# A change to a kernel

A Trainium2 kernel in Tile for eight cores. Each change is traced through the code before it is run; then its result is given, and at the end why.

## The inputs

From the reference program:

~~~python
kernel_name = 'mk_decoder_postln_d1_seqx_r8_0d24fe'
~~~

The reference program's inputs, by name, type and shape, before any split over the cores:

~~~text
x: bfloat16 [16, 100, 128]
ctx_1024: bfloat16 [16, 1444, 128]
L0_attn_Wh: bfloat16 [128, 128]
L0_attn_bh: bfloat16 [128]
L0_attn_Wq: bfloat16 [128, 128]
L0_attn_bq: bfloat16 [128]
L0_attn_Wk: bfloat16 [128, 128]
L0_attn_bk: bfloat16 [128]
L0_attn_Wv: bfloat16 [128, 128]
L0_attn_bv: bfloat16 [128]
L0_attn_beta: bfloat16 [128]
L0_attn_ln_w: bfloat16 [128]
L0_attn_ln_b: bfloat16 [128]
L0_attn_Wo: bfloat16 [128, 128]
L0_attn_bo: bfloat16 [128]
L0_xattn_qln_g: bfloat16 [128]
L0_xattn_qln_b: bfloat16 [128]
L0_xattn_kvln_g: bfloat16 [128]
L0_xattn_kvln_b: bfloat16 [128]
L0_xattn_Wq: bfloat16 [128, 128]
L0_xattn_Wk: bfloat16 [128, 128]
L0_xattn_Wv: bfloat16 [128, 128]
L0_xattn_Wg: bfloat16 [128, 128]
L0_xattn_bg: bfloat16 [128]
L0_xattn_Wo: bfloat16 [128, 128]
L0_ffn_Wr: bfloat16 [128, 8]
L0_ffn_Wg: bfloat16 [8, 128, 512]
L0_ffn_Wu: bfloat16 [8, 128, 512]
L0_ffn_Wd: bfloat16 [8, 512, 128]
~~~

## The kernel

This version passes the check below.

~~~python
import math
import numpy as np
import ml_dtypes
import concourse.tile as tile
from concourse import bass, mybir
N_CORES = 8
NB = 2
NQ = 100
C = 128
NH = 16
KEYS = 1444
NT = 11
REM = KEYS - NT * 128
NE = 8
HID = 512
EPS = 1e-5
NEG = -3e38
HALF = 8 * NQ
DEPTH_SCALE = 1.0 / math.sqrt(12)
F32 = mybir.dt.float32
BF16 = mybir.dt.bfloat16
ALU = mybir.AluOpType
ACT = mybir.ActivationFunctionType
I32 = mybir.dt.int32
DEN_LO, DEN_HI = 1e-25, 1e30
C_ID = 0
C_M144 = 128
C_HM = C_M144 + 144
C_END = C_HM + 4
def _consts():
    a = np.zeros((128, C_END), np.float32)
    a[:, C_ID:C_ID + 128] = np.eye(128)
    j = np.arange(128)
    a[:, C_M144:C_M144 + 128] = (j[:, None] % NH) == (j[None, :] % NH)
    a[:, C_M144 + 128:C_M144 + 144] = (j[:, None] % NH) == np.arange(NH)[None, :]
    for i in range(4):
        a[:, C_HM + i] = ((j % 32) // 8) == i
    return a.astype(ml_dtypes.bfloat16)
def input_shard_spec():
    ax = ("core_a", "core_b", "hbm")
    return {"x": (ax, None, None), "ctx_1024": (ax, None, None)}
def kernel(tc, ins, outs):
    nc = tc.nc
    x, ctx, out = ins["x"], ins["ctx_1024"], outs[0]
    V, S, G, T = nc.vector, nc.scalar, nc.gpsimd, nc.tensor
    consts_d = nc.inline_tensor(_consts())
    from contextlib import ExitStack
    with ExitStack() as es:
        cp = es.enter_context(tc.sbuf_pool(name="cp", bufs=1))
        wk = es.enter_context(tc.sbuf_pool(name="wk", bufs=2))
        pp = es.enter_context(tc.sbuf_pool(name="pp", bufs=4))
        ps = es.enter_context(tc.psum_pool(name="ps", bufs=2))
        def row(name):
            return ins[name][:].unsqueeze(0)
        def col(name):
            return ins[name][:].unsqueeze(1)
        xs = cp.tile([NQ, NB, C], BF16, name="xs")
        nc.sync.dma_start(out=xs[:], in_=x[:, :, :].rearrange("b n c -> n b c"))
        cst = cp.tile([128, C_END], BF16, name="cst")
        S.dma_start(out=cst[:], in_=consts_d[:])
        ident = cst[:, C_ID:C_ID + 128]
        m144 = cst[:, C_M144:C_M144 + 144]
        hmask = cst[:, C_HM:C_HM + 4]
        brow = cp.tile([1, 7, 128], BF16, name="brow")
        BK, BQ, BV, BH, BETA, BO, BG = range(7)
        for i, nm in ((BK, "attn_bk"), (BV, "attn_bv"), (BQ, "attn_bq"), (BH, "attn_bh"), (BETA, "attn_beta")):
            G.dma_start(out=brow[:, i, :], in_=row("L0_" + nm))
        wkvh = cp.tile([128, 3, 128], BF16, name="wkvh")
        wq = cp.tile([128, 128], BF16, name="wq")
        xw = cp.tile([128, 5, 128], BF16, name="xw")
        XQ, XK, XV, XG, XO = range(5)
        cx = cp.tile([128, 23, C], BF16, name="cx")
        wo = cp.tile([128, 128], BF16, name="wo")
        lnw_b = cp.tile([NQ, 128], BF16, name="lnw_b")
        lnb_b = cp.tile([NQ, 128], BF16, name="lnb_b")
        lncol = cp.tile([128, 4], BF16, name="lncol")
        def load_ctx(b, t0, n, eng):
            s0 = 12 * b + t0
            eng.dma_start(out=cx[:, s0:s0 + n, :],
                          in_=ctx[b, 128 * t0:128 * (t0 + n), :].rearrange("(p t) d -> p t d", t=n))
        V.memset(cx[:, 11, :], 0.0)
        nc.sync.dma_start(out=wkvh[:, 0, :], in_=ins["L0_attn_Wk"][:, :])
        nc.sync.dma_start(out=wkvh[:, 1, :], in_=ins["L0_attn_Wv"][:, :])
        nc.sync.dma_start(out=wq[:], in_=ins["L0_attn_Wq"][:, :])
        load_ctx(0, 0, 4, nc.sync)
        nc.sync.dma_start(out=wkvh[:, 2, :], in_=ins["L0_attn_Wh"][:, :])
        nc.sync.dma_start(out=lnw_b[:], in_=ins["L0_attn_ln_w"][:].partition_broadcast(NQ))
        nc.sync.dma_start(out=lnb_b[:], in_=ins["L0_attn_ln_b"][:].partition_broadcast(NQ))
        nc.sync.dma_start(out=xw[:, XK, :], in_=ins["L0_xattn_Wk"][:, :])
        nc.sync.dma_start(out=wo[:], in_=ins["L0_attn_Wo"][:, :])
        nc.sync.dma_start(out=xw[:, XQ, :], in_=ins["L0_xattn_Wq"][:, :])
        nc.sync.dma_start(out=xw[:, XV, :], in_=ins["L0_xattn_Wv"][:, :])
        G.dma_start(out=brow[:, BO, :], in_=row("L0_attn_bo"))
        for i, nm in enumerate(["kvln_g", "kvln_b", "qln_g", "qln_b"]):
            G.dma_start(out=lncol[:, i:i + 1], in_=col("L0_xattn_" + nm))
        G.dma_start(out=brow[:, BG, :], in_=row("L0_xattn_bg"))
        load_ctx(0, 4, 7, nc.sync)
        nc.sync.dma_start(out=xw[:, XG, :], in_=ins["L0_xattn_Wg"][:, :])
        nc.sync.dma_start(out=xw[:, XO, :], in_=ins["L0_xattn_Wo"][:, :])
        nc.sync.dma_start(out=cx[0:REM, 11, :], in_=ctx[0, 128 * NT:KEYS, :])
        nc.sync.dma_start(out=cx[64:64 + REM, 11, :], in_=ctx[1, 128 * NT:KEYS, :])
        load_ctx(1, 0, 11, nc.sync)
        wr = cp.tile([128, NE], BF16, name="wr")
        nc.sync.dma_start(out=wr[:], in_=ins["L0_ffn_Wr"][:, :])
        wg = cp.tile([128, NE, HID], BF16, name="wg")
        wu = cp.tile([128, NE, HID], BF16, name="wu")
        wd = cp.tile([128, NE, HID], BF16, name="wd")
        for h in range(2):
            e = slice(4 * h, 4 * h + 4)
            nc.sync.dma_start(out=wg[:, e, :], in_=ins["L0_ffn_Wg"][e].rearrange("e c h -> c e h"))
            nc.sync.dma_start(out=wu[:, e, :], in_=ins["L0_ffn_Wu"][e].rearrange("e c h -> c e h"))
            nc.sync.dma_start(out=wd[:, e, :].rearrange("p e (t c) -> p e t c", t=4),
                              in_=ins["L0_ffn_Wd"][e].rearrange("e (p t) c -> p e t c", t=4))
        ones = cp.tile([1, 2 * NQ], BF16, name="ones")
        V.memset(ones[:], 1.0)
        vo = cp.tile([NQ, NB, 144], BF16, name="vo")
        V.memset(vo[:, :, 128:144], 1.0)
        tw = cp.tile([1, 4], F32, name="tw")
        S.activation(tw[:, 0:1], ones[:, 0:1], ACT.Sigmoid)
        vext = cp.tile([128, 24, NH, 9], BF16, name="vext")
        V.memset(vext[:, 0:11, :, 8], 1.0)
        V.memset(vext[:, 12:23, :, 8], 1.0)
        for s_, k0 in ((11, 0), (23, 64)):
            G.memset(vext[:, s_, :, :], 0.0)
            G.memset(vext[k0:k0 + REM, s_, :, 8], 1.0)
        xhT = cp.tile([128, 23, 128], BF16, name="xhT")
        neghalf = cp.tile([128, 4], F32, name="neghalf")
        V.memset(neghalf[:], -0.5)
        epsc = cp.tile([128, 2], F32, name="epsc")
        V.memset(epsc[:, 0:1], EPS)
        V.memset(epsc[:, 1:2], EPS * EPS / (1.0 + EPS))
        Pb = [cp.tile([128, HALF + 28], BF16, name="P%d" % i) for i in range(4)]
        for i in range(4):
            G.memset(Pb[i][:, HALF:HALF + 28], 0.0)
        def psm(nm="mm", shape=(128, 512), dt=F32):
            return ps.tile(list(shape), dt, name=nm, tag="mm", bufs=2)
        def psp(nm="pp", shape=(128, 512), dt=F32):
            return ps.tile(list(shape), dt, name=nm, tag="pp", bufs=1)
        def pss():
            return ps.tile([128, 2, 512], F32, name="ss", tag="ss")
        def bn(src, nm):
            st = wk.tile([NQ, 6], F32, name="st" + nm)
            mv = wk.tile([NQ, 2], F32, name="mv" + nm)
            V.bn_stats(st[:], src)
            V.bn_aggr(mv[:], st[:])
            return mv
        def rsqrt(dst, var, eps):
            p, n = var.shape[0], var.shape[1]
            ve = wk.tile([128, 4], F32, name="ve")
            G.tensor_scalar_add(ve[0:p, 0:n], var, eps)
            G.tensor_tensor(out=dst, in0=ve[0:p, 0:n], in1=neghalf[0:p, 0:n], op=ALU.pow)
        xT = cp.tile([128, NB, NQ], BF16, name="xT")
        ks = cp.tile([NQ, NB, 128], BF16, name="ks")
        qT = cp.tile([128, NB, NQ], BF16, name="qT")
        hw = cp.tile([NQ, NB, 128], F32, name="hw")
        hb = cp.tile([NQ, NB, 128], F32, name="hb")
        hmf = cp.tile([128, 4], F32, name="hmf")
        wkm = cp.tile([128, 4, 128], BF16, name="wkm")
        A = cp.tile([128, 4, 512], BF16, name="A")
        wT = cp.tile([128, 3, 128], BF16, name="wT")
        lnf = cp.tile([128, 4], F32, name="lnf")
        Us = [[cp.tile([128, 400], BF16, name="U%d%d" % (b, g)) for g in range(4)] for b in range(NB)]
        x1s = [cp.tile([NQ, 128], F32, name="x1_%d" % b) for b in range(NB)]
        gates = [cp.tile([NQ, 128], F32, name="gate%d" % b) for b in range(NB)]
        x2s = [cp.tile([NQ, 128], F32, name="x2_%d" % b) for b in range(NB)]
        x2bs = [cp.tile([NQ, 128], BF16, name="x2b_%d" % b) for b in range(NB)]
        x2Ts = [cp.tile([128, NQ], BF16, name="x2T_%d" % b) for b in range(NB)]
        xcs = [cp.tile([128, NE, NQ], BF16, name="xc_%d" % b) for b in range(NB)]
        cws = [cp.tile([NQ, NE], F32, name="cw_%d" % b) for b in range(NB)]
        D = {}
        def phase_a(b):
            xb = xs[:, b, :]
            p2 = psm()
            T.matmul(p2[:, 0:144], lhsT=ks[:, b, :], rhs=vo[:, b, :], start=True, stop=True)
            M = wk.tile([128, 144], BF16, name="M")
            V.tensor_mul(M[:], p2[:, 0:144], m144)
            yield "kv"
            p3 = psm()
            T.matmul(p3[0:NQ, 0:144], lhsT=qT[:, b, :], rhs=M[:], start=True, stop=True)
            yield "num"
            r = wk.tile([NQ, 16], F32, name="rden")
            V.reciprocal(r[:], p3[0:NQ, 128:144])
            at = wk.tile([NQ, 128], F32, name="at")
            V.tensor_mul(at[:].rearrange("p (m h) -> p m h", h=NH),
                         p3[0:NQ, 0:128].rearrange("p (m h) -> p m h", h=NH),
                         r[:].unsqueeze(1).to_broadcast([NQ, 8, NH]))
            mv = bn(at[:], "a")
            rs = wk.tile([NQ, 1], F32, name="rsa")
            rsqrt(rs[:], mv[:, 1:2], EPS)
            yield "stat"
            if b:
                yield
            V.scalar_tensor_tensor(at[:], in0=at[:], scalar=mv[:, 0:1], in1=hw[:, b, :],
                                   op0=ALU.subtract, op1=ALU.mult)
            yield "stt"
            gt = wk.tile([NQ, 128], BF16, name="gt")
            V.scalar_tensor_tensor(gt[:], in0=at[:], scalar=rs[:], in1=hb[:, b, :], op0=ALU.mult, op1=ALU.add)
            yield "gt"
            p4 = psm()
            T.matmul(p4[0:NQ, 0:128], lhsT=ones[:, 0:NQ], rhs=brow[:, BO, :], start=True, stop=False)
            pg = psm("gTp", (128, NQ), BF16)
            T.transpose(pg[:], gt[:], ident[0:NQ, 0:NQ])
            yield "T"
            gT = wk.tile([128, NQ], BF16, name="gT")
            V.tensor_copy(gT[:], pg[:])
            yield "gT"
            T.matmul(p4[0:NQ, 0:128], lhsT=gT[:], rhs=wo[:], start=False, stop=True)
            yield "wo"
            y = wk.tile([NQ, 128], F32, name="ya")
            V.scalar_tensor_tensor(y[:], in0=p4[0:NQ, 0:128], scalar=0.0, in1=xb, op0=ALU.max, op1=ALU.add)
            yield from phase_a2(b, y)
        def phase_a2(b, y):
            mv = bn(y[:], "b")
            r2 = wk.tile([NQ, 2], F32, name="r2")
            rsqrt(r2[:, 0:1], mv[:, 1:2], EPS * EPS / (1.0 + EPS))
            yield "stat2"
            if b:
                yield
            z = wk.tile([NQ, 128], BF16, name="z")
            V.tensor_scalar(z[:], y[:], mv[:, 0:1], r2[:, 0:1], op0=ALU.subtract, op1=ALU.mult)
            yield "z"
            pz = psm("zTp", (128, NQ), BF16)
            T.transpose(pz[:], z[:], ident[0:NQ, 0:NQ])
            yield "zT"
            qn = wk.tile([128, NQ], BF16, name="qn")
            V.tensor_scalar(qn[:], pz[:], lnf[:, 2:3], lnf[:, 3:4], op0=ALU.mult, op1=ALU.add)
            D["a", b] = (y, mv, r2, qn)
            yield "qn"
        def make_u(b):
            qn = D["a", b][3]
            ups = []
            for g in range(4):
                up = psm()[:] if g < 2 or b else pss()[:, 0, :] if g == 2 else psp()[:]
                for i in range(4):
                    T.matmul(up[:, NQ * i:NQ * i + NQ], lhsT=A[:, g, 128 * i:128 * i + 128], rhs=qn[:],
                             start=True, stop=True)
                    if b and (4 * g + i) % 3 == 2 and i < 3:
                        yield
                if b == 0 and g % 2 == 0:
                    S.copy(out=Us[b][g][:], in_=up[:, 0:400])
                else:
                    V.tensor_copy(Us[b][g][:], up[:, 0:400])
                if b == 0 or g == 2:
                    yield
        def phase_b(b):
            y, mv, r2, qn = D["a", b]
            p6 = psm()
            T.matmul(p6[0:NQ, 0:128], lhsT=ones[:, 0:NQ], rhs=brow[:, BG, :], start=True, stop=False)
            T.matmul(p6[0:NQ, 0:128], lhsT=qn[:], rhs=wT[:, 1, :], start=False, stop=True)
            yield
            S.activation(gates[b][:], p6[0:NQ, 0:128], ACT.Tanh, scale=0.5)
            for _ in range(5):
                yield
            rsqrt(r2[:, 1:2], mv[:, 1:2], EPS)
            G.tensor_scalar(x1s[b][:], y[:], mv[:, 0:1], r2[:, 1:2], op0=ALU.subtract, op1=ALU.mult)
            G.tensor_scalar(gates[b][:], gates[b][:], 1.0, 0.5, op0=ALU.add, op1=ALU.mult)
            yield
        groups = {0: (0, 2), 6: (2, 2), 1: (4, 4), 2: (8, 4), 3: (12, 4), 4: (16, 4), 5: (20, 3)}
        def pbn(gi, t):
            t0, n = groups[gi]
            if t == 0:
                D["p", gi] = (wk.tile([128, 4, 6], F32, name="cst6"), wk.tile([128, 4, 2], F32, name="cmv", bufs=3),
                              wk.tile([128, 4], F32, name="crs", bufs=3))
            if t < n:
                V.bn_stats(D["p", gi][0][:, t, :], cx[:, t0 + t, :])
        def paggr(gi):
            t0, n = groups[gi]
            st, mv, rs = D["p", gi]
            for t in range(n):
                V.bn_aggr(mv[:, t, :], st[:, t, :])
            rsqrt(rs[:, 0:n], mv[:, 0:n, 1], EPS)
        def pnorm(gi, ts, eng):
            t0, n = groups[gi]
            st, mv, rs = D["p", gi]
            if ("xh", gi) not in D:
                D["xh", gi] = wk.tile([128, 4, 128], BF16, name="xh")
            xh = D["xh", gi]
            for t in ts:
                if t < n:
                    eng.tensor_scalar(xh[:, t, :], cx[:, t0 + t, :], mv[:, t, 0:1], rs[:, t:t + 1],
                                      op0=ALU.subtract, op1=ALU.mult)
        def ptrans(gi):
            t0, n = groups[gi]
            pt = psp("xhTp", (128, 4, 128), BF16)
            for t in range(n):
                T.transpose(pt[:, t, :], D["xh", gi][:, t, :], ident)
                if t == n - 1:
                    V.tensor_scalar(xhT[:, t0:t0 + n, :], pt[:, 0:n, :], lnf[:, 0:1], lnf[:, 1:2],
                                    op0=ALU.mult, op1=ALU.add)
                    if gi == 2:
                        V.memset(xhT[:, 11, REM:64], 0.0)
                        V.memset(xhT[:, 11, 64 + REM:128], 0.0)
                yield
        def vproj(gi):
            t0, n = groups[gi]
            pv = psp()
            for t in range(n):
                T.matmul(pv[:, 128 * t:128 * t + 128], lhsT=xhT[:, t0 + t, :], rhs=wT[:, 0, :], start=True, stop=True)
                if t < n - 1:
                    yield
            m = 3 if gi == 2 else n
            V.tensor_copy(vext[:, t0:t0 + m, :, 0:8],
                          pv[:, 0:128 * m].rearrange("p (t h e) -> p t h e", h=NH, e=8))
            if gi == 2:
                for s_, k0 in ((11, 0), (23, 64)):
                    V.tensor_copy(vext[k0:k0 + REM, s_, :, 0:8],
                                  pv[k0:k0 + REM, 384:512].rearrange("p (h e) -> p h e", e=8))
            yield
        SC = 1.0 / math.sqrt(8.0)
        def score(k, slot, half, parts):
            P = Pb[k % 4]
            sp = pss()
            for g2 in range(2):
                for (b, k0, kn) in parts:
                    T.matmul(sp[k0:k0 + kn, g2, 0:400], lhsT=xhT[:, slot, k0:k0 + kn],
                             rhs=Us[b][2 * half + g2][:], start=True, stop=True, tile_position=(0, k0))
            S.activation(P[:, 0:HALF].rearrange("p (g c) -> p g c", g=2), sp[:, :, 0:400], ACT.Exp, scale=SC)
        def apply(k, slot, half, parts):
            P = Pb[k % 4]
            for (b, k0, kn) in parts:
                vs = 23 if k0 else slot
                for h in range(8):
                    hh = 8 * half + h
                    T.matmul(acc[:, b, 9 * hh:9 * hh + 9], lhsT=P[:, NQ * h:NQ * h + 128],
                             rhs=vext[:, vs, hh, :], start=(k == 0 and h == 0),
                             stop=(slot == (11 if b == 0 else 22)), skip_group_check=True)
        def layernorm(y, dsts):
            mv = bn(y, "c")
            rs = wk.tile([NQ, 1], F32, name="rsc")
            rsqrt(rs[:], mv[:, 1:2], EPS)
            yield 2
            for d in dsts:
                V.tensor_scalar(d, y, mv[:, 0:1], rs[:], op0=ALU.subtract, op1=ALU.mult)
        def psa(nm="ch", shape=(128, 512), dt=F32):
            return ps.tile(list(shape), dt, name=nm, tag="acc", bufs=1)
        acs = cp.tile([NQ, NB, 144], F32, name="acs")
        okt = cp.tile([NQ, NB, NH], BF16, name="okt")
        okc = cp.tile([128, 1], BF16, name="okc")
        V.memset(okc[:], 1.0)
        okr = cp.tile([1, 1], I32, name="okr")
        chy = [cp.tile([NQ, 128], F32, name="chy%d" % b) for b in range(NB)]
        chm = [cp.tile([NQ, 2], F32, name="chm%d" % b) for b in range(NB)]
        chr_ = [cp.tile([NQ, 1], F32, name="chr%d" % b) for b in range(NB)]
        def safe(b):
            den = acs[:, b, 8::9]
            lo = wk.tile([NQ, NH], F32, name="lo")
            V.tensor_scalar(lo[:], den, DEN_LO, None, op0=ALU.is_ge)
            V.scalar_tensor_tensor(okt[:, b, :], in0=den, scalar=DEN_HI, in1=lo[:], op0=ALU.is_le, op1=ALU.mult)
        def exact(b):
            ua = wk.tile([128, NH, NQ], BF16, name="ua", bufs=1)
            for g in range(4):
                V.tensor_copy(ua[:, 4 * g:4 * g + 4, :].rearrange("c h q -> c (h q)"), Us[b][g][:])
            r0 = 64 * b
            with tc.For_i(0, NH) as h:
                us = wk.tile([128, NQ], BF16, name="us", bufs=1)
                V.tensor_copy(us[:], ua[:, bass.ds(h, 1), :].rearrange("c o q -> c (o q)"))
                sc = wk.tile([NQ, 12, 128], F32, name="sc", bufs=1)
                pr = wk.tile([NQ, 12, 128], BF16, name="pr", bufs=1)
                V.memset(sc[:, 11, :], NEG)
                for n, (s0, c0, cn, d0) in enumerate(((12 * b, 0, 512, 0), (12 * b + 4, 0, 512, 512),
                                                     (12 * b + 8, 0, 384, 1024), (11, r0, REM, 1408 + r0))):
                    st = psa("sx") if n % 2 else psp("sx")
                    T.matmul(st[0:NQ, 0:cn], lhsT=us[:],
                             rhs=xhT[:].rearrange("c t k -> c (t k)")[:, 128 * s0 + c0:128 * s0 + c0 + cn],
                             start=True, stop=True)
                    V.tensor_copy(sc[:].rearrange("q t k -> q (t k)")[:, d0:d0 + cn], st[0:NQ, 0:cn])
                nm = wk.tile([NQ, 1], F32, name="nmax", bufs=1)
                V.tensor_reduce(out=nm[:], in_=sc[:], op=ALU.max, axis=mybir.AxisListType.XY)
                V.tensor_scalar_mul(nm[:], nm[:], -SC)
                S.activation(pr[:], sc[:], ACT.Exp, scale=SC, bias=nm[:])
                pT = wk.tile([128, 12, NQ], BF16, name="pT", bufs=1)
                ve = wk.tile([128, 12, 9], BF16, name="vec", bufs=1)
                V.tensor_copy(ve[:], vext[:, 12 * b:12 * b + 12, bass.ds(h, 1), :].rearrange("k t o e -> k t (o e)"))
                for c in range(3):
                    pt = psp("pTp", (128, 4, NQ), BF16)
                    for t in range(4):
                        T.transpose(pt[:, t, :], pr[:, 4 * c + t, :], ident[0:NQ, 0:NQ])
                    V.tensor_copy(pT[:, 4 * c:4 * c + 4, :], pt[:])
                po = psa("pvp")
                for t in range(12):
                    T.matmul(po[0:NQ, 0:9], lhsT=pT[:, t, :], rhs=ve[:, t, :], start=(t == 0), stop=(t == 11))
                V.tensor_copy(acs[:, b, :].rearrange("q (h e) -> q h e", e=9)[:, bass.ds(h, 1), :]
                              .rearrange("q o e -> q (o e)"), po[0:NQ, 0:9])
        def post_attn(b, pst, fresh=True):
            if fresh:
                V.tensor_copy(acs[:, b, :], acc[0:NQ, b, :])
                yield
            t9 = acs[:, b, :].rearrange("q (h e) -> q h e", e=9)
            r = wk.tile([NQ, NH], F32, name="rx")
            V.reciprocal(r[:], t9[:, :, 8])
            yg = wk.tile([NQ, NH, 8], F32, name="yg")
            V.tensor_mul(yg[:], t9[:, :, 0:8], r[:].unsqueeze(2).to_broadcast([NQ, NH, 8]))
            yb = wk.tile([NQ, 128], BF16, name="yb")
            V.tensor_mul(yb[:], yg[:].rearrange("q h e -> q (h e)"), gates[b][:])
            yield
            py = pst("yTp", (128, NQ), BF16)
            T.transpose(py[:], yb[:], ident[0:NQ, 0:NQ])
            yT = wk.tile([128, NQ], BF16, name="yT")
            V.tensor_copy(yT[:], py[:])
            yield
            po = pst("wop")
            T.matmul(po[0:NQ, 0:128], lhsT=yT[:], rhs=wT[:, 2, :], start=True, stop=True)
            y, mv, rs = chy[b], chm[b], chr_[b]
            V.tensor_add(y[:], po[0:NQ, 0:128], x1s[b][:])
            yield
            st = wk.tile([NQ, 6], F32, name="stc")
            V.bn_stats(st[:], y[:])
            V.bn_aggr(mv[:], st[:])
            rsqrt(rs[:], mv[:, 1:2], EPS)
            yield
            V.tensor_scalar(x2bs[b][:], y[:], mv[:, 0:1], rs[:], op0=ALU.subtract, op1=ALU.mult)
            yield
            px = pst("x2Tp", (128, NQ), BF16)
            T.transpose(px[:], x2bs[b][:], ident[0:NQ, 0:NQ])
            V.tensor_copy(x2Ts[b][:], px[:])
            yield
            V.tensor_scalar(x2s[b][:], y[:], mv[:, 0:1], rs[:], op0=ALU.subtract, op1=ALU.mult)
            pr = pst("lgp")
            T.matmul(pr[0:NQ, 0:NE], lhsT=x2Ts[b][:], rhs=wr[:], start=True, stop=True)
            yield
            lg = wk.tile([NQ, NE], F32, name="lg")
            V.tensor_copy(lg[:], pr[0:NQ, 0:NE])
            mx = wk.tile([NQ, 8], F32, name="mx")
            V.max(mx[:], lg[:])
            nm = wk.tile([NQ, 1], F32, name="nmx")
            V.tensor_scalar(nm[:], mx[:, 0:1], mx[:, 1:2], -0.5, op0=ALU.add, op1=ALU.mult)
            mk = wk.tile([NQ, NE], F32, name="mk")
            V.tensor_scalar(mk[:], lg[:], mx[:, 1:2], 0.5 * DEPTH_SCALE, op0=ALU.is_ge, op1=ALU.mult)
            yield
            th = wk.tile([NQ, NE], F32, name="th")
            S.activation(th[:], lg[:], ACT.Tanh, bias=nm[:])
            V.scalar_tensor_tensor(cws[b][:], in0=th[:], scalar=1.0, in1=mk[:], op0=ALU.add, op1=ALU.mult)
            yield
        def scale_x(b, pst):
            dg = wk.tile([NQ, NE, NQ], BF16, name="dg")
            for k in range(2):
                V.tensor_mul(dg[:, 4 * k:4 * k + 4, :], ident[0:NQ, 0:NQ].unsqueeze(1).to_broadcast([NQ, 4, NQ]),
                             cws[b][:, 4 * k:4 * k + 4].unsqueeze(2).to_broadcast([NQ, 4, NQ]))
                yield
            for k in range(2):
                pc = pst()
                T.matmul(pc[:, 0:400], lhsT=x2bs[b][:], rhs=dg[:, 4 * k:4 * k + 4, :].rearrange("q e n -> q (e n)"),
                         start=True, stop=True)
                V.tensor_copy(xcs[b][:, 4 * k:4 * k + 4, :].rearrange("c e n -> c (e n)"), pc[:, 0:400])
                yield
        def lagged(g):
            for n, _ in enumerate(g):
                yield
                if n == 3:
                    yield
        mine = [cp.tile([NQ, C], BF16, name="mine%d" % b) for b in range(NB)]
        class Ffn:
            def __init__(self, b, late):
                self.b, self.late, self.ps, self.h, self.s, self.c = b, late, {}, {}, {}, {}
                self.po, self.y, self.n = None, x2s[b], 0
            def g(self, e, slot):
                self.ps[e] = slot
                for t in range(4):
                    T.matmul(slot[0][:, NQ * t:NQ * t + NQ], lhsT=wg[:, e, t::4], rhs=x2Ts[self.b][:],
                             start=True, stop=True)
            def u(self, e):
                for t in range(4):
                    T.matmul(self.ps[e][1][:, NQ * t:NQ * t + NQ], lhsT=wu[:, e, t::4],
                             rhs=x2Ts[self.b][:] if e < self.late else xcs[self.b][:, e, :], start=True, stop=True)
            def gu(self, e, again=False):
                if again:
                    slot = self.ps[e]
                elif (8 * self.b + e) % 3 == 0:
                    slot = (psm()[:], psm()[:])
                else:
                    t = pss()
                    slot = (t[:, 0, :], t[:, 1, :])
                self.g(e, slot)
                self.u(e)
            def silu(self, e):
                if e not in self.s:
                    self.s[e] = wk.tile([128, 400], BF16, name="sg", bufs=6)
                S.activation(self.s[e][:], self.ps[e][0][:, 0:400], ACT.Silu)
            def mul(self, e):
                if e not in self.h:
                    self.h[e] = wk.tile([128, 400], BF16, name="hh", bufs=6)
                V.tensor_mul(self.h[e][:], self.s[e][:], self.ps[e][1][:, 0:400])
            def copy(self, e):
                if e not in self.c:
                    self.c[e] = wk.tile([128, 400], BF16, name="ub", bufs=3)
                S.copy(out=self.c[e][:], in_=self.ps[e][1][:, 0:400])
            def mul_pool(self, e):
                if e not in self.h:
                    self.h[e] = wk.tile([128, 400], BF16, name="hh", bufs=6)
                G.tensor_mul(self.h[e][:], self.s[e][:], self.c[e][:])
            def down(self, e):
                late = e < self.late
                if late:
                    po = psa("dn")
                else:
                    po = self.po = self.po or psp("facc")
                for t in range(4):
                    T.matmul(po[0:NQ, 0:128], lhsT=self.h[e][:, NQ * t:NQ * t + NQ],
                             rhs=wd[:, e, 128 * t:128 * t + 128], start=(t == 0 and (late or self.n == self.late)),
                             stop=(t == 3 and (late or self.n == NE - 1)))
                self.n += 1
                self.h[e] = po
            def add(self, e):
                y = wk.tile([NQ, 128], F32, name="yl", bufs=2)
                V.scalar_tensor_tensor(y[:], in0=self.h[e][0:NQ, 0:128], scalar=cws[self.b][:, e:e + 1],
                                       in1=self.y[:], op0=ALU.mult, op1=ALU.add)
                self.y = y
            def residual(self):
                y = wk.tile([NQ, 128], F32, name="yf")
                V.tensor_add(y[:], self.po[0:NQ, 0:128], self.y[:])
                self.y = y
            def stats(self):
                self.mv = bn(self.y[:], "c")
                self.rs = wk.tile([NQ, 1], F32, name="rsc")
                rsqrt(self.rs[:], self.mv[:, 1:2], EPS)
            def norm(self):
                V.tensor_scalar(mine[self.b][:], self.y[:], self.mv[:, 0:1], self.rs[:], op0=ALU.subtract, op1=ALU.mult)
            def final(self):
                mv = bn(self.y[:], "c")
                sd = wk.tile([NQ, 1], F32, name="sd")
                S.activation(sd[:], mv[:, 1:2], ACT.Sqrt, bias=epsc[0:NQ, 0:1])
                V.reciprocal(sd[:], sd[:])
                V.tensor_scalar(mine[self.b][:], self.y[:], mv[:, 0:1], sd[:], op0=ALU.subtract, op1=ALU.mult)
        def weights_a():
            for i in range(4):
                S.mul(wkm[:, i, :], xw[:, XK, :], hmf[:, i:i + 1])
        def weights_b():
            for gp in range(2):
                pa = pss()
                for g2 in range(2):
                    g = 2 * gp + g2
                    T.matmul(pa[:, g2, :], lhsT=xw[32 * g:32 * g + 32, XQ, :],
                             rhs=wkm[32 * g:32 * g + 32, :, :].rearrange("p i d -> p (i d)"),
                             start=True, stop=True, tile_position=(32 * g, 0))
                S.copy(out=A[:, 2 * gp:2 * gp + 2, :], in_=pa[:])
        def weights_c(ks_):
            pt = psm("wTp", (128, 3, 128), BF16)
            for k in ks_:
                T.transpose(pt[:, k, :], xw[:, (XV, XG, XO)[k], :], ident)
            V.tensor_copy(out=wT[:, ks_[0]:ks_[-1] + 1, :],
                          in_=pt[:, ks_[0]:ks_[-1] + 1, :])
        def pull(g, n=1):
            for _ in range(n):
                if next(g, "end") == "end":
                    return
        def chain(*gs):
            for g in gs:
                yield from g
        man = es.enter_context(tc.manual_schedule())
        jk = ps.tile([128, 512], F32, name="junk", tag="acc", bufs=1)
        def warm(n):
            for _ in range(n):
                T.matmul(jk[:, 0:128], lhsT=cst[:, 0:128], rhs=cst[:, 0:128], start=True, stop=True)
        ptx = psm("xTp", (128, NB, NQ), BF16)
        for b in range(NB):
            T.transpose(ptx[:, b, :], xs[:, b, :], ident[0:NQ, 0:NQ])
        V.tensor_copy(xT[:], ptx[:])
        V.tensor_copy(hmf[:], hmask)
        pkv = [pss() for b in range(NB)]
        def proj(o, b, wi, rows):
            for j, rr in enumerate(rows):
                T.matmul(o, lhsT=ones[:, 0:NQ], rhs=brow[:, rr, :], start=(j == 0), stop=False)
            T.matmul(o, lhsT=xT[:, b, :], rhs=wkvh[:, wi, :], start=False, stop=True)
            return o
        ko = proj(pkv[0][0:NQ, 0, 0:128], 0, 0, [BK])
        S.activation(ks[:, 0, :], ko, ACT.Sigmoid)
        vp = psm("vp")
        proj(vp[0:NQ, 0:128], 0, 1, [BV])
        V.tensor_copy(vo[:, 0, 0:128], vp[0:NQ, 0:128])
        pq = psp("pq")
        T.matmul(pq[:, 0:200], lhsT=brow[:, BQ, :], rhs=ones[:], start=True, stop=False)
        T.matmul(pq[:, 0:200], lhsT=wq[:], rhs=xT[:].rearrange("c b q -> c (b q)"), start=False, stop=True)
        S.activation(qT[:].rearrange("c b q -> c (b q)"), pq[:, 0:200], ACT.Sigmoid)
        pbn(0, 0)
        p2 = psm()
        T.matmul(p2[:, 0:144], lhsT=ks[:, 0, :], rhs=vo[:, 0, :], start=True, stop=True)
        M = wk.tile([128, 144], BF16, name="M")
        V.tensor_mul(M[:], p2[:, 0:144], m144)
        h0 = proj(pkv[1][0:NQ, 0, 0:128], 0, 2, [BH, BETA])
        hb0 = wk.tile([NQ, 128], BF16, name="hb0", bufs=1)
        V.tensor_mul(hb0[:], h0, lnb_b[:])
        p3 = psm()
        T.matmul(p3[0:NQ, 0:144], lhsT=qT[:, 0, :], rhs=M[:], start=True, stop=True)
        r = wk.tile([NQ, 16], F32, name="rden")
        V.reciprocal(r[:], p3[0:NQ, 128:144])
        aa = wk.tile([NQ, 128], F32, name="at")
        V.tensor_mul(aa[:].rearrange("p (m h) -> p m h", h=NH),
                     p3[0:NQ, 0:128].rearrange("p (m h) -> p m h", h=NH),
                     r[:].unsqueeze(1).to_broadcast([NQ, 8, NH]))
        V.tensor_mul(hw[:, 0, :], h0, lnw_b[:])
        mva = bn(aa[:], "a")
        k1 = proj(pkv[0][0:NQ, 0, 0:128], 1, 0, [BK])
        ph = psm("hbTp", (128, NQ), BF16)
        T.transpose(ph[:], hb0[:], ident[0:NQ, 0:NQ])
        hbT = wk.tile([128, NQ], BF16, name="hbT", bufs=1)
        S.copy(out=hbT[:], in_=ph[:])
        S.activation(ks[:, 1, :], k1, ACT.Sigmoid)
        rs = wk.tile([NQ, 1], F32, name="rsa")
        rsqrt(rs[:], mva[:, 1:2], EPS)
        at_ = wk.tile([NQ, 128], BF16, name="atb", bufs=1)
        V.scalar_tensor_tensor(at_[:], in0=aa[:], scalar=mva[:, 0:1], in1=hw[:, 0, :],
                               op0=ALU.subtract, op1=ALU.mult)
        pP2 = psp("pP2")
        T.matmul(pP2[0:NQ, 0:128], lhsT=ones[:, 0:NQ], rhs=brow[:, BO, :], start=True, stop=False)
        T.matmul(pP2[0:NQ, 0:128], lhsT=hbT[:], rhs=wo[:], start=False, stop=True)
        P2 = wk.tile([NQ, 128], F32, name="P2", bufs=1)
        S.copy(out=P2[:], in_=pP2[0:NQ, 0:128])
        weights_a()
        pg = psm("gTp", (128, NQ), BF16)
        T.transpose(pg[:], at_[:], ident[0:NQ, 0:NQ])
        gT = wk.tile([128, NQ], BF16, name="gT")
        V.tensor_copy(gT[:], pg[:])
        p4 = psm()
        T.matmul(p4[0:NQ, 0:128], lhsT=gT[:], rhs=wo[:], start=True, stop=True)
        pbn(0, 1)
        paggr(0)
        ya = wk.tile([NQ, 128], F32, name="ya")
        V.scalar_tensor_tensor(ya[:], in0=p4[0:NQ, 0:128], scalar=rs[:], in1=P2[:], op0=ALU.mult, op1=ALU.add)
        V.scalar_tensor_tensor(ya[:], in0=ya[:], scalar=0.0, in1=xs[:, 0, :], op0=ALU.max, op1=ALU.add)
        a0 = phase_a2(0, ya)
        S.activation(tw[:, 1:2], epsc[0:1, 0:1], ACT.Exp)
        weights_b()
        pull(a0)
        V.tensor_copy(lnf[:], lncol[:])
        V.tensor_scalar_mul(lnf[:, 2:3], lnf[:, 2:3], (1.0 + EPS) ** -0.5)
        pnorm(0, [0, 1], V)
        weights_c([0])
        warm(8)
        pull(a0)
        for _ in ptrans(0):
            pass
        pull(a0)
        warm(3)
        pull(a0)
        for _ in vproj(0):
            pass
        pbn(6, 0)
        pbn(6, 1)
        paggr(6)
        for _ in make_u(0):
            pass
        a1 = phase_a(1)
        steps = []
        for t in range(NT):
            for half in range(2):
                steps.append((t, half, [(0, 0, 128)]))
        for half in range(2):
            steps.append((11, half, [(0, 0, 64), (1, 64, 64)]))
        for t in range(NT):
            for half in range(2):
                steps.append((12 + t, half, [(1, 0, 128)]))
        fill = {}
        def at(k, g, n=100):
            for i in range(k, k + n):
                fill.setdefault(i, []).append(g)
        def call(f, *args):
            f(*args)
            yield
        def twice(g):
            while next(g, "end") != "end":
                next(g, "end")
                yield
        def vh1(c0, wi, rows):
            o = psm("vh")[0:NQ, 0:128]
            proj(o, 1, wi, rows)
            if c0 == 0:
                V.tensor_copy(vo[:, 1, 0:128], o)
            else:
                V.tensor_mul(hw[:, 1, :], o, lnw_b[:])
                V.tensor_mul(hb[:, 1, :], o, lnb_b[:])
        a1 = phase_a(1)
        at(0, call(pnorm, 6, [0, 1], V), 1)
        at(1, twice(ptrans(6)), 1)
        for t in range(4):
            at(t // 2, call(pbn, 1, t), 1)
        at(1, call(paggr, 1), 1)
        at(2, call(vh1, 0, 1, [BV]), 1)
        at(3, twice(vproj(6)), 1)
        at(3, call(pnorm, 1, [0], G), 1)
        at(4, call(pnorm, 1, [1, 2, 3], V), 1)
        at(4, call(vh1, 128, 2, [BH, BETA]), 1)
        at(5, twice(ptrans(1)), 2)
        v1 = vproj(1)
        at(7, twice(v1), 1)
        at(7, twice(v1), 1)
        a1u = chain(a1, make_u(1))
        for k in (3, 5, 6, 7, 7, 8, 11, 11, 12, 12, 14, 14, 15, 15):
            at(k, a1u, 1)
        at(16, a1u)
        at(9, call(weights_c, [1, 2]))
        at(13, phase_b(0))
        at(26, phase_b(1))
        plan = {2: ((5, 5, 5, 5), 5, (7, 7, 10, 10), (11, 11, 12, 12), (13, 14)),
                3: ((10, 10, 11, 11), 12, (12, 13, 17, 17), (17, 18, 18, 19), (21, 21)),
                4: ((18, 18, 19, 19), 20, (21, 21, 22, 24), (25, 26, 27, 28), (30, 31)),
                5: ((24, 24, 25), 26, (27, 27, 28), (33, 34, 35), (37, 38))}
        for g, (kb, ka, kn, kt, kv) in plan.items():
            for t, k in enumerate(kb):
                at(k, call(pbn, g, t), 1)
            at(ka, call(paggr, g), 1)
            for t, k in enumerate(kn):
                at(k, call(pnorm, g, [t], G if t < (2 if g < 4 else 3) else V), 1)
            pt_, vp_ = ptrans(g), twice(vproj(g))
            for k in kt:
                at(k, pt_, 1)
            for k in kv:
                at(k, vp_, 1)
        at(35, call(safe, 0), 1)
        pc0 = chain(post_attn(0, psm), scale_x(0, psm))
        for k in (25, 25, 27, 29, 30, 32, 34, 36, 37, 38, 39, 41, 43, 44):
            at(k, pc0, 1)
        for k, st in enumerate(steps):
            score(k, *st)
            if k == 1:
                acc = ps.tile([128, 2, 144], F32, name="acc", tag="acc", bufs=1)
            if k >= 2:
                apply(k - 2, *steps[k - 2])
            for g in fill.get(k, []):
                pull(g)
        for k in (44, 45):
            apply(k, *steps[k])
        for k in range(46, 90):
            for g in fill.get(k, []):
                pull(g)
        every = [cp.tile([NQ, N_CORES, C], BF16, name="every%d" % b) for b in range(NB)]
        with tc.collective(replica_groups=[list(range(8))], shared_outs=[e[:] for e in every], sems=2) as cc:
            def send(b):
                cc.remote_dma_broadcast_einops(every[b][:], mine[b][:], remote_sem=cc.sems[b],
                                               repeat="R p f -> S p R f")
            def store(b):
                cc.wait_inc(cc.sems[b], 16, acquire=[every[b][:]])
                o = out[b::2, :, :].rearrange("r n c -> n r c")
                nc.sync.dma_start(out=o[0:96], in_=every[b][0:96])
                S.dma_start(out=o[96:NQ], in_=every[b][96:NQ])
            S.activation(tw[:, 3:4], epsc[0:1, 0:1], ACT.Silu)
            f0, f1 = Ffn(0, 0), Ffn(1, 3)
            c1 = post_attn(1, psa)
            def c(n=1):
                pull(c1, n)
            def mm2():
                return (psm()[:], psm()[:])
            f0.gu(0)
            f0.gu(1)
            c()
            safe(1)
            f0.silu(0)
            f0.silu(1)
            pk = psp("okp")
            T.matmul(pk[0:1, 0:NB * NH], lhsT=okc[0:NQ, :], rhs=okt[:].rearrange("q b h -> q (b h)"),
                     start=True, stop=True)
            V.tensor_reduce(out=okr[:], in_=pk[0:1, 0:NB * NH], op=ALU.min, axis=mybir.AxisListType.X)
            f0.gu(2)
            safe_rows = nc.values_load(okr[0:1, 0:1])
            with tc.If(safe_rows != NQ):
                for b in range(NB):
                    exact(b)
                for _ in chain(post_attn(0, psa, False), scale_x(0, psa)):
                    pass
                for e in range(3):
                    f0.gu(e, True)
                f0.silu(0)
                f0.silu(1)
            f0.mul(0)
            f0.copy(1)
            f0.silu(2)
            c()
            f0.gu(3)
            f0.mul_pool(1)
            f0.down(0)
            f0.silu(3)
            f0.copy(3)
            f0.mul(2)
            f0.gu(4)
            f0.silu(4)
            c()
            f0.mul_pool(3)
            f0.down(2)
            c()
            f0.gu(5)
            f0.silu(5)
            f0.copy(5)
            c()
            f0.down(1)
            f0.mul(4)
            f0.gu(6)
            f0.silu(6)
            f0.down(3)
            c()
            f0.mul_pool(5)
            f0.gu(7)
            f0.silu(7)
            f0.down(4)
            c()
            f0.mul(6)
            c()
            f1.gu(0)
            f1.silu(0)
            f0.down(5)
            c()
            f0.mul(7)
            f1.gu(1)
            f0.down(6)
            c()
            f1.silu(1)
            f1.copy(1)
            f1.mul(0)
            dg = wk.tile([NQ, NE - 3, NQ], BF16, name="dg1", bufs=1)
            G.tensor_mul(dg[:], ident[0:NQ, 0:NQ].unsqueeze(1).to_broadcast([NQ, NE - 3, NQ]),
                         cws[1][:, 3:NE].unsqueeze(2).to_broadcast([NQ, NE - 3, NQ]))
            f0.down(7)
            f0.residual()
            f0.stats()
            f1.gu(2)
            f1.silu(2)
            f1.mul_pool(1)
            f1.down(0)
            f1.mul(2)
            px = psp("xcp")
            T.matmul(px[:, 0:500], lhsT=x2bs[1][:], rhs=dg[:].rearrange("q e n -> q (e n)"), start=True, stop=True)
            S.copy(out=xcs[1][:, 3:NE, :].rearrange("c e n -> c (e n)"), in_=px[:, 0:500])
            f1.add(0)
            f0.norm()
            send(0)
            f1.gu(3)
            f1.silu(3)
            f1.copy(3)
            f1.down(2)
            f1.gu(4)
            f1.silu(4)
            f1.mul_pool(3)
            f1.mul(4)
            f1.add(2)
            f1.gu(5)
            f1.silu(5)
            f1.copy(5)
            f1.down(1)
            f1.mul_pool(5)
            f1.down(4)
            f1.add(1)
            f1.gu(6)
            f1.silu(6)
            f1.mul(6)
            f1.down(3)
            f1.gu(7)
            f1.silu(7)
            S.activation(tw[:, 2:3], epsc[0:1, 0:1], ACT.Sqrt)
            f1.mul(7)
            f1.down(6)
            f1.down(5)
            f1.down(7)
            store(0)
            f1.residual()
            f1.final()
            send(1)
            store(1)
~~~

## The check

Each version is built for the chip and then run in the instruction-level simulator with its race detector on. The run must end, and the outputs must be finite and agree with the reference within bounds. A version can fail by a data race, a semaphore race, a deadlock, NaN or inf, wrong values, a read of memory that it has not written, or a refusal by the build. The simulator fills memory that was never written with NaN and refuses most reads of bytes that still belong to an earlier tile. Tile gives a tile its slot at its first write; tiles of one tag take their slots in the order in which the code first writes them, while other ready work may be reordered; a deadlock over slots is found when the kernel is built.

## Change 1, to the kernel above

~~~diff
--- before.py
+++ after.py
@@ -409,12 +409,12 @@
             rsqrt(rs[:], mv[:, 1:2], EPS)
             yield
             V.tensor_scalar(x2bs[b][:], y[:], mv[:, 0:1], rs[:], op0=ALU.subtract, op1=ALU.mult)
+            V.tensor_scalar(x2s[b][:], y[:], mv[:, 0:1], rs[:], op0=ALU.subtract, op1=ALU.mult)
             yield
             px = pst("x2Tp", (128, NQ), BF16)
             T.transpose(px[:], x2bs[b][:], ident[0:NQ, 0:NQ])
             V.tensor_copy(x2Ts[b][:], px[:])
             yield
-            V.tensor_scalar(x2s[b][:], y[:], mv[:, 0:1], rs[:], op0=ALU.subtract, op1=ALU.mult)
             pr = pst("lgp")
             T.matmul(pr[0:NQ, 0:NE], lhsT=x2Ts[b][:], rhs=wr[:], start=True, stop=True)
             yield
@@ -462,10 +462,10 @@
                 for t in range(4):
                     T.matmul(self.ps[e][1][:, NQ * t:NQ * t + NQ], lhsT=wu[:, e, t::4],
                              rhs=x2Ts[self.b][:] if e < self.late else xcs[self.b][:, e, :], start=True, stop=True)
-            def gu(self, e, again=False):
+            def gu(self, e, again=False, mm=False):
                 if again:
                     slot = self.ps[e]
-                elif (8 * self.b + e) % 3 == 0:
+                elif mm:
                     slot = (psm()[:], psm()[:])
                 else:
                     t = pss()
@@ -474,11 +474,11 @@
                 self.u(e)
             def silu(self, e):
                 if e not in self.s:
-                    self.s[e] = wk.tile([128, 400], BF16, name="sg", bufs=6)
+                    self.s[e] = wk.tile([128, 400], BF16, name="sg", bufs=8)
                 S.activation(self.s[e][:], self.ps[e][0][:, 0:400], ACT.Silu)
             def mul(self, e):
                 if e not in self.h:
-                    self.h[e] = wk.tile([128, 400], BF16, name="hh", bufs=6)
+                    self.h[e] = wk.tile([128, 400], BF16, name="hh", bufs=8)
                 V.tensor_mul(self.h[e][:], self.s[e][:], self.ps[e][1][:, 0:400])
             def copy(self, e):
                 if e not in self.c:
@@ -486,7 +486,7 @@
                 S.copy(out=self.c[e][:], in_=self.ps[e][1][:, 0:400])
             def mul_pool(self, e):
                 if e not in self.h:
-                    self.h[e] = wk.tile([128, 400], BF16, name="hh", bufs=6)
+                    self.h[e] = wk.tile([128, 400], BF16, name="hh", bufs=8)
                 G.tensor_mul(self.h[e][:], self.s[e][:], self.c[e][:])
             def down(self, e):
                 late = e < self.late
@@ -496,9 +496,9 @@
                     po = self.po = self.po or psp("facc")
                 for t in range(4):
                     T.matmul(po[0:NQ, 0:128], lhsT=self.h[e][:, NQ * t:NQ * t + NQ],
-                             rhs=wd[:, e, 128 * t:128 * t + 128], start=(t == 0 and (late or self.n == self.late)),
-                             stop=(t == 3 and (late or self.n == NE - 1)))
-                self.n += 1
+                             rhs=wd[:, e, 128 * t:128 * t + 128], start=(t == 0 and (late or self.n == 0)),
+                             stop=(t == 3 and (late or self.n == NE - 1 - self.late)))
+                self.n += not late
                 self.h[e] = po
             def add(self, e):
                 y = wk.tile([NQ, 128], F32, name="yl", bufs=2)
@@ -733,13 +733,13 @@
                 nc.sync.dma_start(out=o[0:96], in_=every[b][0:96])
                 S.dma_start(out=o[96:NQ], in_=every[b][96:NQ])
             S.activation(tw[:, 3:4], epsc[0:1, 0:1], ACT.Silu)
-            f0, f1 = Ffn(0, 0), Ffn(1, 3)
+            f0, f1 = Ffn(0, 0), Ffn(1, 4)
             c1 = post_attn(1, psa)
             def c(n=1):
                 pull(c1, n)
             def mm2():
                 return (psm()[:], psm()[:])
-            f0.gu(0)
+            f0.gu(0, mm=True)
             f0.gu(1)
             c()
             safe(1)
@@ -760,94 +760,96 @@
                     f0.gu(e, True)
                 f0.silu(0)
                 f0.silu(1)
+            f0.copy(1)
+            c()
+            f0.silu(2)
+            f0.gu(5)
+            f0.mul_pool(1)
+            f0.silu(5)
+            f0.mul(2)
+            c()
+            f0.copy(5)
+            f0.down(1)
             f0.mul(0)
-            f0.copy(1)
-            f0.silu(2)
-            c()
+            c()
+            f0.mul_pool(5)
             f0.gu(3)
-            f0.mul_pool(1)
+            c()
+            f0.gu(6)
+            f0.silu(3)
+            f0.gu(4, mm=True)
+            f0.silu(6)
+            f0.down(5)
+            f0.copy(3)
+            f0.mul(6)
             f0.down(0)
-            f0.silu(3)
-            f0.copy(3)
-            f0.mul(2)
-            f0.gu(4)
             f0.silu(4)
-            c()
+            f0.down(2)
             f0.mul_pool(3)
-            f0.down(2)
-            c()
-            f0.gu(5)
-            f0.silu(5)
-            f0.copy(5)
-            c()
-            f0.down(1)
-            f0.mul(4)
-            f0.gu(6)
-            f0.silu(6)
+            c()
+            f0.down(6)
+            f0.copy(4)
+            c()
+            f0.gu(7)
+            f0.mul_pool(4)
+            c()
+            f1.gu(2)
+            f0.silu(7)
+            c()
             f0.down(3)
-            c()
-            f0.mul_pool(5)
-            f0.gu(7)
-            f0.silu(7)
+            f1.silu(2)
+            f0.mul(7)
+            f1.gu(0, mm=True)
+            c()
+            f1.copy(2)
             f0.down(4)
-            c()
-            f0.mul(6)
-            c()
-            f1.gu(0)
+            f0.down(7)
+            dg = wk.tile([NQ, NE - 4, NQ], BF16, name="dg1", bufs=1)
+            G.tensor_mul(dg[:], ident[0:NQ, 0:NQ].unsqueeze(1).to_broadcast([NQ, NE - 4, NQ]),
+                         cws[1][:, 4:NE].unsqueeze(2).to_broadcast([NQ, NE - 4, NQ]))
             f1.silu(0)
-            f0.down(5)
-            c()
-            f0.mul(7)
             f1.gu(1)
-            f0.down(6)
-            c()
+            f0.residual()
+            f1.mul(0)
+            f1.gu(3)
             f1.silu(1)
+            f1.mul_pool(2)
+            f0.stats()
+            px = psp("xcp")
+            T.matmul(px[:, 0:400], lhsT=x2bs[1][:], rhs=dg[:].rearrange("q e n -> q (e n)"), start=True, stop=True)
+            f1.silu(3)
+            f1.down(0)
+            S.copy(out=xcs[1][:, 4:NE, :].rearrange("c e n -> c (e n)"), in_=px[:, 0:400])
+            f1.mul(3)
             f1.copy(1)
-            f1.mul(0)
-            dg = wk.tile([NQ, NE - 3, NQ], BF16, name="dg1", bufs=1)
-            G.tensor_mul(dg[:], ident[0:NQ, 0:NQ].unsqueeze(1).to_broadcast([NQ, NE - 3, NQ]),
-                         cws[1][:, 3:NE].unsqueeze(2).to_broadcast([NQ, NE - 3, NQ]))
-            f0.down(7)
-            f0.residual()
-            f0.stats()
-            f1.gu(2)
-            f1.silu(2)
+            f1.gu(7, mm=True)
+            f1.add(0)
+            f1.gu(4)
             f1.mul_pool(1)
-            f1.down(0)
-            f1.mul(2)
-            px = psp("xcp")
-            T.matmul(px[:, 0:500], lhsT=x2bs[1][:], rhs=dg[:].rearrange("q e n -> q (e n)"), start=True, stop=True)
-            S.copy(out=xcs[1][:, 3:NE, :].rearrange("c e n -> c (e n)"), in_=px[:, 0:500])
-            f1.add(0)
+            f1.silu(7)
             f0.norm()
             send(0)
-            f1.gu(3)
-            f1.silu(3)
-            f1.copy(3)
+            f1.gu(6)
+            f1.silu(4)
+            f1.mul(7)
             f1.down(2)
-            f1.gu(4)
-            f1.silu(4)
-            f1.mul_pool(3)
-            f1.mul(4)
+            f1.silu(6)
+            f1.gu(5, mm=True)
             f1.add(2)
-            f1.gu(5)
+            f1.copy(4)
+            f1.mul(6)
+            f1.down(1)
             f1.silu(5)
-            f1.copy(5)
-            f1.down(1)
-            f1.mul_pool(5)
+            S.activation(tw[:, 2:3], epsc[0:1, 0:1], ACT.Sqrt)
+            f1.mul_pool(4)
+            f1.down(7)
+            f1.add(1)
+            f1.down(6)
+            f1.mul(5)
+            f1.down(3)
+            f1.add(3)
             f1.down(4)
-            f1.add(1)
-            f1.gu(6)
-            f1.silu(6)
-            f1.mul(6)
-            f1.down(3)
-            f1.gu(7)
-            f1.silu(7)
-            S.activation(tw[:, 2:3], epsc[0:1, 0:1], ACT.Sqrt)
-            f1.mul(7)
-            f1.down(6)
             f1.down(5)
-            f1.down(7)
             store(0)
             f1.residual()
             f1.final()
~~~

### Trace

1. Hunks in diff order.
 - `post_attn`: the `x2s[b]` write moves up two yield segments, beside `x2bs[b]`.
 - `gu`: gains `mm`; it picks tag "mm" (two one-bank tiles) if set, else one two-bank "ss" tile. The old modulo rule is gone.
 - `sg` and `hh`: bufs 6 to 8 at all three sites.
 - `down`: `start`/`stop` use `self.n`, which now counts only non-late experts.
 - `Ffn(1, 4)`: one more late expert; `f0.gu(0, mm=True)`.
 - The FFN body is reordered. `dg` and `px` shrink to four experts (400 columns), `xcs[1]` is written for 4:8, `f1.add(3)` is added, and some experts swap between `mul` and `copy`/`mul_pool`.

2. Moved `x2s`. Its operands are `y`, `mv` and `rs`, all written by the fifth segment (`bn_stats`, `bn_aggr`, `rsqrt`), and the write is now in the sixth. Readers are `f0.residual()` and `f1.add(0)`, much later. The number of yields stays at ten, so the 14 pulls of `pc0` still cover ten of `post_attn` and four of `scale_x`.

3. Are there still ten `c()` calls, each before what needs it? Pull 1 comes after `f0.gu(1)`. Then: 2 after `copy(1)`, 3 after `mul(2)`, 4 after `mul(0)`, 5 after `gu(3)`, 6 after `mul_pool(3)`, 7 after `copy(4)`, 8 after `mul_pool(4)`, 9 after `f0.silu(7)`, 10 after `f1.gu(0, mm=True)`. Pull 7 writes `x2Ts[1]`; its first FFN reader `f1.gu(2)` follows pull 8. Pull 10 writes `cws[1]`; the `G.tensor_mul` into `dg` comes after it.

4. Do `late` and the operands agree? `u` takes `x2Ts` for e < 4, so f1's 2, 0, 1, 3 need no `xcs[1]`. Experts 7, 4, 6, 5 read it, and all four `gu` calls follow `S.copy(out=xcs[1][:, 4:NE...` in the code. `dg[:]` is [100, 4, 100], flattened to 400, which matches `px[:, 0:400]` and the 4x100 destination. 400 fp32 is 1600 bytes, inside one bank. The Pool multiply reads only SBUF, so it is legal by engine.

5. "ss" slots A and B, by hand. Before the If: f0.1 A, f0.2 B. Later:
 - f0.5 takes A; f0.1's readers `silu(1)` and `copy(1)` precede it.
 - f0.3 takes B after `silu(2)`, `mul(2)`.
 - f0.6 takes A after `silu(5)`, `copy(5)`.
 - f0.7 takes B after `silu(3)`, `copy(3)`.
 - f1.2 takes A after `silu(6)`, `mul(6)`.
 - f1.1 takes B after `f0.silu(7)`, `f0.mul(7)`.
 - f1.3 takes A after `f1.silu(2)`, `f1.copy(2)`.
 - f1.4 takes B after `f1.silu(1)`, `f1.copy(1)`.
 - f1.6 takes A after `f1.silu(3)`, `f1.mul(3)`.
 Every slot wait points backward in code order, so no cycle forms here.

6. "mm" pairs: f0.0, f0.4, f1.0, f1.7, f1.5. f0.4 follows `silu(0)`, `mul(0)`. f1.0 follows `f0.silu(4)`, `f0.copy(4)`. f1.7 follows `f1.silu(0)`, `f1.mul(0)`. f1.5 follows `f1.silu(7)`, `f1.mul(7)`. The generator `c1` draws from `psa`, not this tag, so nothing else contends.

7. The "pp" tag has one buffer. `okp` is read by the `tensor_reduce`, and tiles in `exact` close inside the If. f0's `facc` opens at `down(1)` and is last read by `f0.residual()`, before `px = psp("xcp")`. `px` is read by the `S.copy`; f1's `facc` opens at `f1.down(7)`, later. No second "pp" tile falls inside either accumulation.

8. The "acc" tag, one buffer. Pull 9 holds the last reader of `lgp`. f1's late order is down 0, add 0, down 2, add 2, down 1, add 1, down 3, add 3. Each `add` precedes the next late `down`, so the slot always frees. Late `down(3)` lies between non-late `down(6)` and `down(4)`; might it clear their accumulation? The Trainium skill's PSUM page limits the first matmul's clearing to its own bank and quadrants, and "acc" and "pp" are different banks.

9. Start and stop counts. f0, late 0: order 1, 5, 0, 2, 6, 3, 4, 7. At `down(1)` `self.n` is 0, so `start` at t = 0; at `down(7)` it is 7, equal to `NE - 1 - 0`, so `stop` at t = 3. f1: the non-late order is 7, 6, 4, 5 with n = 0, 1, 2, 3; start on 7, stop on 5, since `NE - 1 - 4` is 3. Late downs start and stop alone and add `not late`, which is 0. Each partial sum is included once.

10. Does each `down` have its `h`? f0: mul_pool 1, 5, 3, 4 and mul 0, 2, 6, 7 all precede their downs. f1: mul 0, 3, 7, 6, 5 and mul_pool 2, 1, 4 likewise. Each `mul_pool` follows its `silu` and `copy`: f0 1, 5, 3, 4; f1 2, 1, 4. All eight experts appear once for each core half.

11. Rotating SBUF tags. "ub" (3): f0 1, 5, 3, 4, then f1 2, 1, 4. f0.4 reuses 1's slot after `mul_pool(1)`; f1.2 reuses 5's; f1.1 reuses f0.3's; f1.4 reuses f0.4's; all consumers are earlier. "hh" (8) writes run f0 1, 2, 0, 5, 6, 3, 4, 7, then f1 0, 2, 3, 1, 7, 6, 4, 5. f1.0 reuses h1 after `f0.down(1)`, f1.5 reuses h7 after `f0.down(7)`. "sg" (8): the last, f1.5, comes after `f0.mul(7)`. "yl" (2): add(3) takes add(2)'s slot, whose reader `add(1)` is earlier.

12. Space: four more 800-byte tiles, 3200 bytes per partition, less 200 in `dg1`. Growth is small and the large tiles (weights at 24 KiB, the rest a few KiB each) stay far from the limit.

13. The If path. It rewrites `ps[0..2]` and `s[0]`, `s[1]`, and needs those slots still held. `f0.copy(1)`, `f0.silu(2)`, `f0.mul(0)` all come after the If, and no `gu` recycles them before it. `c1` has been pulled once, so `acs[1]` may still be replaced before pull 2.

14. Collective: `f0.norm()` precedes `send(0)`, `store(0)` follows every f1 down, and `send(1)` follows `f1.final()`. The semaphore use in `send` and `store` is untouched, and no wait was removed. `f1.final` reads the `y` from `residual`, which adds `self.po` and add(3)'s output.

15. Weighing: no fault emerged. The riskiest new access is `f1.down(3)` taking the single "acc" bank in the middle of the `facc` accumulation; it is closed by `f1.add(1)` before it and by the separate tag "pp". The forecast is a pass, with remaining doubt on scheduling that the printed lines do not show.

Verdict before the run: it passes the check (chance of passing: 91 in 100).

### Result

The version passed the check.

## Why change 1 passed

A near version read memory that it had not written, or went out of bounds:

~~~text
concourse.bass_interp.WorkerFailure: Worker process crashed during simulation: 1 (exit code 1), 2 (exit code 1), 3 (exit code 1), 4 (exit code 1), 5 (exit code 1), 6 (exit code 1), 7 (exit code 1), 8 (exit code 1)
Worker 1 raised RuntimeError: Attempt to read data for psum tensor facc_1857 (id: 155) accessed memory that's potentially conflicting with
- xcp_1770 (line 138, id: 145)
(The other workers' errors are in this exception's `raised`, and on stderr.)
~~~

From that version to this one:

~~~diff
--- before.py
+++ after.py
@@ -497,7 +497,7 @@
                 for t in range(4):
                     T.matmul(po[0:NQ, 0:128], lhsT=self.h[e][:, NQ * t:NQ * t + NQ],
-                             rhs=wd[:, e, 128 * t:128 * t + 128], start=(t == 0 and (late or self.n == self.late)),
-                             stop=(t == 3 and (late or self.n == NE - 1)))
-                self.n += 1
+                             rhs=wd[:, e, 128 * t:128 * t + 128], start=(t == 0 and (late or self.n == 0)),
+                             stop=(t == 3 and (late or self.n == NE - 1 - self.late)))
+                self.n += not late
                 self.h[e] = po
             def add(self, e):
~~~

The easiest place to break was the one-bank "pp" tag, which holds `xcp` and then f1's `facc`. The down order for f1 is 0, 2, 1 (late), then 7, 6, late 3, 4, 5. Its first non-late down is `f1.down(7)`, with one late expert still to come.

With `self.n += not late`, n is 0 there, so `self.n == 0` gives `start` on the first matmul. At `f1.down(5)` n is 3, equal to `NE - 1 - self.late`, so `stop` falls on the last.

The near version kept `self.n == self.late` with `self.n += 1`. At `f1.down(7)` only three late downs had run, so n was 3, not 4: no `start`. At the next, `f1.down(6)`, n was 4, so `start` came one expert late. The first matmul of `facc` therefore accumulated onto a bank last owned by `xcp`. That fits the message: reading data for `facc_1857` met memory of `xcp_1770`. The message does not name the instruction; likely it is that first matmul of `f1.down(7)`.

The rule: a PSUM group's first matmul must carry the start flag, unless an earlier start left the bits of its columns clear or the region was set to 0 first (PSUM skill page); the refusal of another tile's bytes is the checker's.

On a chip. No chip run of this version is shown, and a pass in the simulator leaves that open.

The trace in hindsight. The forecast was right. Step 9 decided it: it recounts n as 0, 1, 2, 3 over experts 7, 6, 4, 5, with start on 7 and stop on 5.

Step 10 is false in "All eight experts appear once for each core half": the two `Ffn` objects are the two batch entries, b = 0 and 1, run on every core; the count of eight downs each is right.

Step 12 rests on a rough estimate of "the large tiles"; the build settles that space. The pass also settles the slot order of steps 5 to 8 in the build and simulator. The run does not show whether the `If` arm of step 13 was taken.

To carry over. When late experts are interleaved with an accumulation group, recount the counter that sets `start` and `stop` at the group's real first and last member; a counter that also counts the others, with `start` tested at `self.late`, works only if they all come first.
